# A change to a kernel

A Trainium2 kernel in raw Bass. Each change is traced through the code before it is run; then its result is given, and at the end why.

## The inputs

From the reference program:

~~~python
kernel_name = 'mk_decoder_preln_d1_seqx_r4_64c6d7'
~~~

The reference program's inputs, by name, type and shape:

~~~text
x: float32 [4, 512, 512]
itok_BxS_13_99985: int32 [4, 512]
ctx_2048: float32 [4, 512, 512]
L0_attn_Wq: float32 [512, 512]
L0_attn_bq: float32 [512]
L0_attn_Wk: float32 [512, 512]
L0_attn_bk: float32 [512]
L0_attn_Wv: float32 [512, 512]
L0_attn_bv: float32 [512]
L0_attn_Wo: float32 [512, 512]
L0_attn_bo: float32 [512]
L0_ffn_w_gate: float32 [2048, 512]
L0_ffn_w_up: float32 [2048, 512]
L0_ffn_w_down: float32 [512, 2048]
L0_ffn_ln_weight: float32 [2048]
~~~

## The kernel

This version passes the check below. Parts that the changes do not touch are left out, as marked.

~~~python
from contextlib import ExitStack
import numpy as np
import concourse.bass as bass
from concourse import mybir
F32, F32R, BF16, F16, I32 = mybir.dt.float32, mybir.dt.float32r, mybir.dt.bfloat16, mybir.dt.float16, mybir.dt.int32
ALU, ACT, AX = mybir.AluOpType, mybir.ActivationFunctionType, mybir.AxisListType
P = 128
BATCH, SEQ, D = 4, 512, 512
TOK = BATCH * SEQ
HEADS, HD = 16, 32
GH = P // HD
HG = HEADS // GH
# ... lines 13 to 22 stand in the diff
EXPERTS, VOCAB = 4, 25000
IDS_PER_EXPERT = VOCAB // EXPERTS
IDS = TOK // P
ROUTED_TILES = TOK // P + EXPERTS - 1
# ... lines 27 to 29 left out
ROUTE_COUNTED, ROUTE_STEPS = 10, 32
# ... lines 31 to 36 left out
CHK = F // FC
TILES = TOK // P
WCHUNKS = 4
CHUNK = D * F // P // WCHUNKS
# ... lines 41 to 45 left out
XQ_STEPS, HQ_STEPS = 3, 5
def attention_phase(nc, io, x1, slot_tokens, sh):
    xin = io["x"]
    with ExitStack() as ctx:
        def sb(name, shape, dt=F32):
            return ctx.enter_context(nc.sbuf_tensor(name, shape, dt))
        def ps(name, shape, dt=F32):
            return ctx.enter_context(nc.psum_tensor(name, shape, dt))
        def sem(name):
            return ctx.enter_context(nc.semaphore(name))
        ident, rows, expert_of = sh["ident"], sh["rows"], sh["expert_of"]
# ... lines 57 to 61 left out
        bq_sb, bk_sb = sb("bq_sb", [P, HG]), sb("bk_sb", [P, HG])
        bv_sb, bo_sb = sb("bv_sb", [P, D]), sb("bo_sb", [P, D])
        ident_bf = sb("ident_bf", [P, P], BF16)
        window_mask = sb("window_mask", [P, P], BF16)
        minus_half = sb("minus_half", [P, TT])
        one_col = sb("one_col", [P, 1])
        bn_st = sb("bn_st", [P, TT, 6])
        bn_mv = sb("bn_mv", [P, TT, 2])
# ... lines 70 to 77 stand in the diff
        norm = sb("norm", [P, SEQ])
        probs = sb("probs", [P, 2 * GH * SEQ + GH * BAND])
        sinks = sb("sinks", [P, GH, SINKS])
        sinks_T = sb("sinks_T", [GH * SINKS, 2, P])
        v_sinks = sb("v_sinks", [GH * SINKS, HG, GH * HD])
        aT_hi, aT_lo = sb("aT_hi", [P, HG, SEQ], F32R), sb("aT_lo", [P, HG, SEQ], F32R)
# ... lines 84 to 88 left out
        above = sb("above", [P, EXPERTS + 1, IDS])
        chosen = sb("chosen", [P, EXPERTS, IDS])
        in_row = sb("in_row", [P, EXPERTS, IDS])
        row_total = sb("row_total", [P, EXPERTS])
        before, ones = norm[:, 0:P], norm[:, P:2 * P]
# ... lines 94 to 102 left out
        slot = sb("slot", [P, IDS], I32)
# ... lines 104 to 110 left out
        reached = sb("reached", [P, EXPERTS - 1, ROUTED_TILES])
        expert_f = sb("expert_f", [P, ROUTED_TILES])
        s_ps = ps("s_ps", [P, GH, SEQ])
        pT_ps = ps("pT_ps", [P, 2, GH * P])
        pv_ps = ps("pv_ps", [P, SEQ])
        side_ps = ps("side_ps", [P, SEQ])
        w_loaded = {n: sem(f"w{n}_loaded") for n in "qkvo"}
        bias_loaded, wide_bias_loaded, biases_ready = sem("bias_loaded"), sem("wide_bias_loaded"), sem("biases_ready")
        consts_ready, w_hi_ready, w_lo_ready = sem("consts_ready"), sem("w_hi_ready"), sem("w_lo_ready")
# ... lines 120 to 126 stand in the diff
        sinks_gathered = sem("sinks_gathered")
        v_sinks_cleared, v_sinks_loaded = sem("v_sinks_cleared"), sem("v_sinks_loaded")
        v_moved, c_split, rows_clipped = sem("v_moved"), sem("c_split"), sem("rows_clipped")
        c_loaded = [sem(f"c_loaded{n}") for n in range(EXPERTS)]
        piece_loaded, piece_done = sem("piece_loaded"), sem("piece_done")
        ids_loaded, route, counted, route_consts = sem("ids_loaded"), sem("route"), sem("counted"), sem("route_consts")
        list_cleared, list_written, list_loaded = sem("list_cleared"), sem("list_written"), sem("list_loaded")
        scores_ready, max_ready, exp_done = sem("scores_ready"), sem("max_ready"), sem("exp_done")
# ... lines 135 to 141 left out
        def slots_of(qt):
            sink, kts, _ = blocks(qt)
            return kts[:2] + (["sink"] if sink else []) + kts[2:] + (["rinv"] if qt == TT - 1 else [])
        def width(qt):
            sink, kts, _ = blocks(qt)
            return SINKS * sink + P * len(kts)
        SLOTS = 4
# ... lines 149 to 156 stand in the diff
            return b * (GU * SLOTS) + (g * TT + qt) * SLOTS + k
        def copies_before(b, g, qt, k):
# ... lines 159 to 165 stand in the diff
        TURNED = {(1, 3): "X0", (2, 0): "X1", (2, 1): "X2", (2, 2): "X3"}
        def taken(b, name):
            return name not in LATE if b == 0 else name in LAST if b == BATCH - 1 else True
        def round_of(b, kinds):
            names = AHEAD if b < 0 else [n for n in IN_ROUND if taken(b, n)]
            return [n for n in names if n[0] in kinds]
        def nth(b, name, kinds="XQKVO"):
            return sum(len(round_of(r, kinds)) for r in range(-1, b)) + round_of(b, kinds).index(name) + 1
        def nth_in(b, g, name, kinds="XQKVO"):
            return nth(b if g else -1, name, kinds)
        def heads_of(g, name):
            return int(name[1]) + (HG if g >= 2 else 0)
        def projected(b, g, qt):
            name = PROJECTED[g].split()[qt]
            return None if name == "-" or (g and not taken(b, name)) else name
        def turned(b, g, qt):
# ... lines 182 to 188 stand in the diff
        stage = {"q": weights[0], "k": weights[1], "v": v_next, "o": xres}
        with nc.Block() as block:
            @block.sync
            def _(sp):
                for t in range(TT):
                    sp.dma_start(xn[:, t, :], xin[t * P:t * P + P, :]).then_inc(first_loaded[t], 16)
                for n in "qkvo":
                    sp.dma_start(stage[n][:], io[f"w{n}"].rearrange("(k p) n -> p k n", p=P)).then_inc(w_loaded[n], 16)
                    if n == "q":
                        sp.dma_start(tid[:], io["tid"].rearrange("(p t) one -> p (t one)", p=P)).then_inc(ids_loaded, 16)
                        sp.dma_start(bq_sb[:], io["bq"]).then_inc(bias_loaded, 16)
# ... lines 200 to 215 stand in the diff
                        sp.dma_start(v_sinks[SINKS * h:SINKS * h + SINKS, :, HD * h:HD * h + HD], heads[:, :, h, :])\
                            .then_inc(v_sinks_loaded, 16)
                def load_piece(b, n):
                    if b or n:
                        sp.wait_ge(piece_done, b * PIECES + n)
                    cols = slice(n % 2 * CHUNK // 2, n % 2 * CHUNK // 2 + CHUNK // 2)
                    sp.dma_start(w_piece[:], io["w_ffn"][bass.ds(b * WCHUNKS + n // 2, 1), :, cols].rearrange("one p n -> p (one n)"))\
                        .then_inc(piece_loaded, 16)
                def load_expert(n):
                    sp.dma_start((xn, v_next)[n % 2][:], io["c"][SPLIT_ORDER[n]].rearrange("(k p) n -> p k n", p=P))\
                        .then_inc(c_loaded[n], 16)
                def load_x(b):
                    sp.dma_start(xn[:], xin[b * SEQ:b * SEQ + SEQ, :].rearrange("(t p) d -> p t d", p=P)).then_inc(x_loaded, 16)
# ... lines 229 to 265 stand in the diff
                sp.dma_start(rows[:], slot_tokens.rearrange("(p s) one -> p (s one)", p=P)).then_inc(list_loaded, 16)
                batch(BATCH - 1, True)
                for t in range(TT):
                    sp.wait_ge(x1_ready, t + 1)
                    sp.dma_start(x1[(BATCH - 1) * SEQ + t * P:(BATCH - 1) * SEQ + t * P + P, :], xres[:, t, :]).then_inc(last_stored, 16)
                sp.wait_ge(last_stored, TT * 16)
                sp.wait_ge(list_loaded, 16)
            @block.gpsimd
            def _(pool):
                nc.gpsimd.memset(ident[:], 0.0).then_inc(consts_ready, 1)
                nc.gpsimd.memset(ident_bf[:], 0.0).then_inc(consts_ready, 1)
                nc.gpsimd.memset(window_mask[:], 0.0).then_inc(consts_ready, 1)
# ... lines 278 to 286 left out
                nc.gpsimd.memset(ones, 1.0).then_inc(route_consts, 1)
                nc.gpsimd.memset(before, 1.0).then_inc(route_consts, 1)
# ... lines 289 to 305 left out
                def split(b, g):
                    pool.wait_ge(attn_ready, b * HG + g + 1)
                    if g == HG:
                        pool.wait_ge(side_left, nth(b + 1, "O3"))
                    nc.gpsimd.tensor_tensor(aT_hi[:, g % HG, :], norm[:], one_col[:].to_broadcast([P, SEQ]), ALU.mult)\
                        .then_inc(attn_hi_ready, 1)
                    pool.wait_ge(attn_hi_ready, b * HG + g + 1)
                    nc.gpsimd.tensor_tensor(aT_lo[:, g % HG, :], norm[:], aT_hi[:, g % HG, :].bitcast(F32), ALU.subtract)\
                        .then_inc(attn_split, 1)
                rstds(0)
                pool.wait_ge(list_cleared, 16)
                pool.wait_ge(route, ROUTE_STEPS)
# ... lines 318 to 330 left out
                def expert_hi(n):
                    e = SPLIT_ORDER[n]
                    pool.wait_ge(c_loaded[n], 16)
                    if e != PLACE["v"]:
                        pool.wait_ge(side_done, nth(BATCH - 1, "K3"))
                    nc.gpsimd.tensor_tensor(place(sh["w_hi"], e), (xn, v_next)[n % 2][:],
                                            one_col[:].unsqueeze(2).to_broadcast([P, DK, D]), ALU.mult).then_inc(c_split, 1)
                def expert_lo(n):
                    e = SPLIT_ORDER[n]
                    pool.wait_ge(c_split, 2 * n + 1)
                    nc.gpsimd.tensor_tensor(place(sh["w_lo"], e), (xn, v_next)[n % 2][:], place(sh["w_hi"], e).bitcast(F32),
                                            ALU.subtract).then_inc(c_split, 1)
                def add_bo(b):
                    pool.wait_ge(wide_bias_loaded, 32)
# ... lines 345 to 376 left out
                split(b, 2)
# ... lines 378 to 380 left out
                split(b, 3)
            @block.scalar
            def _(act):
                nc.scalar.preload_act_table(ACT.Exp)
                def weight_hi(i, n):
                    act.wait_ge(w_loaded[n], 16)
                    nc.scalar.activation(w_hi[n][:], stage[n][:], ACT.Identity, scale=SCALE if n == "q" else 1.0)\
                        .then_inc(w_hi_ready, 1)
                def x_hi(r, t, bank):
# ... lines 390 to 411 stand in the diff
                    for h in (2 * s, 2 * s + 1):
                        nc.scalar.activation(weights[qt][:, h, at:at + width(qt)], s_ps[:, h, 0:width(qt)], ACT.Exp,
                                             bias=neg_max[:, qt % 2, h:h + 1],
                                             accum_out=sums[:, g % 2, qt, h:h + 1]).then_inc(exp_done, 1)
                def copy_slot(b, g, qt, k):
                    act.wait_ge(slot_transposed, slots_before(b, g, qt, k) + 1)
                    slot = slots_of(qt)[k]
                    if slot == "sink":
                        out, turned_p = sinks_T[:, QUERY_PLACE[qt] % 2, :], pT_ps[0:GH * SINKS, 0, 0:P]
                    else:
                        a, z = columns(qt, slot)
                        out, turned_p = weights[qt][:, :, a:z], pT_ps[:, 0, :].rearrange("p (h n) -> p h n", h=GH)
                    nc.scalar.activation(out, turned_p, ACT.Identity).then_inc(slot_copied[0], 1)
                def unit(b, g, qt, last):
                    nxt = (g, qt + 1) if qt + 1 < TT else (g + 1, 0)
                    more = not (last and nxt == (HG, 0))
                    copy_slot(b, g, qt, 0)
                    if more:
                        exps(b, *nxt, 0)
                        exps(b, *nxt, 1)
# ... lines 432 to 438 stand in the diff
                    if g and not last and qt % 2:
                        n = 2 * (g - 1) + qt // 2
                        act.wait_ge(piece_loaded, b * (16 * PIECES) + 16 * n + 16)
                        nc.scalar.activation(w_piece[:], w_piece[:], ACT.Abs,
# ... lines 443 to 450 stand in the diff
                    for g in range(1, HG if last else HG + 1):
                        for qt in range(TT):
                            unit(b, g, qt, last)
# ... lines 454 to 457 left out
            def _(dve):
# ... lines 459 to 464 left out
                def variance_of(b, t):
                    nc.vector.bn_aggr(bn_mv[:, t, :], bn_st[:, t, :]).then_inc(stats_done, 1)
                    dve.wait_ge(stats_done, b * TT + t + 1)
                    nc.vector.tensor_scalar(var_eps[:, t:t + 1], bn_mv[:, t, 1:2], LN_EPS, None, ALU.add).then_inc(eps_added, 1)
                def normalize(b, t):
                    dve.wait_ge(rstd_ready, b + 1)
                    nc.vector.tensor_scalar(xn[:, t, :], xn[:, t, :], bn_mv[:, t, 0:1], rstd[:, t:t + 1],
                                            ALU.subtract, ALU.mult).then_inc(xn_ready, 1)
                def weight_lo(i, n):
                    dve.wait_ge(w_hi_ready, i + 1)
                    nc.vector.scalar_tensor_tensor(w_lo[n][:], stage[n][:], SCALE if n == "q" else 1.0,
                                                   w_hi[n][:].bitcast(F32), ALU.mult, ALU.subtract).then_inc(w_lo_ready, 1)
                def x_lo(r, t, bank):
                    dve.wait_ge(side_hi, nth(r, f"X{t}", "XQK"))
# ... lines 479 to 489 stand in the diff
                def x1_of(b, t, bank, done):
                    dve.wait_ge(bo_added, b * TT + TT)
                    nc.vector.tensor_tensor(xres[:, t, :], bank, xres[:, t, :], ALU.add).then_inc(done, 1)
                done = [0]
                def then(instruction):
                    done[0] += 1
                    instruction.then_inc(route, 1)
                    dve.wait_ge(route, done[0])
# ... lines 498 to 509 left out
                nc.vector.tensor_scalar(bq_sb[:], bq_sb[:], SCALE, None, ALU.mult).then_inc(biases_ready, 1)
                dve.wait_ge(biases_ready, 1)
                weight_lo(2, "v")
                qk_lo(0, "Q", nth(-1, "Q0", "XQK"))
                qk_lo(0, "K", nth(-1, "K0", "XQK"), pT_ps[:, 0, :])
# ... lines 515 to 520 left out
                then(nc.vector.memset(above[:, EXPERTS, :], 0.0))
                for e in range(1, EXPERTS):
                    then(nc.vector.tensor_scalar(above[:, e, :], tid_f[:], float(e * IDS_PER_EXPERT), None, ALU.is_ge))
                then(nc.vector.tensor_tensor(chosen[:], above[:, 0:EXPERTS, :], above[:, 1:EXPERTS + 1, :], ALU.subtract))
                then(nc.vector.tensor_reduce(row_total[:], chosen[:], AX.X, ALU.add))
# ... lines 526 to 536 stand in the diff
                                            AX.X, ALU.max, negate=True).then_inc(max_ready, 1)
                def invert(b, g):
                    dve.wait_ge(exp_done, units_before(b, g + 1, 0) * GH)
                    if g:
                        dve.wait_ge(rinv_widened, b * HG + g)
                    nc.vector.reciprocal(rinv[:], sums[:, g % 2]).then_inc(rinv_ready, 1)
                def attn_of(b, g):
                    dve.wait_ge(slot_copied[1], copies_before(b, g, TT - 1, SLOTS - 1) + 1)
                    dve.wait_ge(heads_done, b * HG + g + 1)
                    nc.vector.tensor_tensor(norm[:], pv_ps[:], norm[:], ALU.mult).then_inc(attn_ready, 1)
                def copy_slot(b, g, qt, k):
                    slot = slots_of(qt)[k]
                    dve.wait_ge(slot_transposed, slots_before(b, g, qt, k) + 1)
                    if slot == "rinv":
                        nc.vector.tensor_copy(norm[:], pT_ps[:, 1, :]).then_inc(slot_copied[1], 1)
# ... lines 552 to 555 left out
                def unit(b, g, qt, last):
                    nxt = (g, qt + 1) if qt + 1 < TT else (g + 1, 0)
# ... lines 558 to 575 left out
                    if qt >= 2:
                        a, z = columns(qt, "sink")
                        dve.wait_ge(exp_done, units_before(b, g, qt) * GH + GH)
# ... lines 579 to 587 left out
                    if name and name[0] == "O":
                        dve.wait_ge(side_done, nth(b, name))
# ... lines 590 to 599 left out
                    if last and (g, qt) in BO_UNITS:
# ... lines 601 to 603 left out
                        nc.vector.tensor_tensor(xres[:, t, :], xres[:, t, :], bo_sb[:], ALU.add).then_inc(bo_added, 1)
                    if last and (g, qt) == (HG - 1, 2):
                        e = SPLIT_ORDER[-1]
                        dve.wait_ge(c_split, 2 * EXPERTS - 1)
                        nc.vector.tensor_tensor(place(sh["w_lo"], e), v_next[:], place(sh["w_hi"], e).bitcast(F32), ALU.subtract)\
                            .then_inc(c_split, 1)
                    if (g, qt) == (HG, 0):
                        dve.wait_ge(side_left, nth(b, "V3"))
                        nc.vector.tensor_copy(v_sb[:], v_next[:]).then_inc(v_moved, 1)
# ... lines 613 to 616 left out
                then(nc.vector.tensor_reduce(tiles_of[:], tile_full[:], AX.X, ALU.add))
                then(nc.vector.memset(first_tile[:], 0.0))
                then(nc.vector.tensor_tensor_scan(first_tile[:, 1:EXPERTS + 1], ones[:, 0:EXPERTS], tiles_of[:], 0.0,
                                                  ALU.mult, ALU.add))
                then(nc.vector.scalar_tensor_tensor(base[:], first_tile[:, 0:EXPERTS], float(P), counts[:, 0, :], ALU.mult, ALU.add))
                then(nc.vector.tensor_tensor(rank[:], in_row[:], base[:].unsqueeze(2).to_broadcast([P, EXPERTS, IDS]), ALU.add))
                then(nc.vector.scalar_tensor_tensor(rank[:], rank[:], -1.0, chosen[:], ALU.add, ALU.mult))
                then(nc.vector.tensor_reduce(slot_f[:], rank[:].rearrange("p e t -> p t e"), AX.X, ALU.add))
                then(nc.vector.tensor_copy(slot[:], slot_f[:]))
                then(nc.vector.tensor_scalar(slot_tile[:], slot[:], P.bit_length() - 1, None, ALU.arith_shift_right))
                then(nc.vector.tensor_scalar(slot_row[:], slot[:], P - 1, None, ALU.bitwise_and))
                then(nc.vector.scalar_tensor_tensor(slot_at[:], slot_row[:], float(ROUTED_TILES), slot_tile[:], ALU.mult, ALU.add))
                for e in range(1, EXPERTS):
                    then(nc.vector.tensor_scalar(reached[:, e - 1, :], tile_no_f[:], first_tile[:, e:e + 1], None, ALU.is_ge))
# ... lines 631 to 638 stand in the diff
                    for g in range(1, HG if last else HG + 1):
                        for qt in range(TT):
                            unit(b, g, qt, last)
                for b in range(BATCH - 1):
# ... lines 643 to 646 left out
                nc.vector.tensor_scalar(sh["rows_from"][:], rows[:], float(TOK - 1), None, ALU.min).then_inc(rows_clipped, 1)
                attn_of(b, HG - 1)
                for t in range(TT):
                    dve.wait_ge(o_projected, t + 1)
                    x1_of(b, t, s_ps[:, t, :], x1_ready)
            @block.tensor
            def _(pe):
# ... lines 654 to 662 left out
                def project(name, out, blocks_):
                    i = int(name[1])
                    rows, cols = slice(i * P, i * P + P), slice(i * P, i * P + P)
                    if name[0] == "O":
                        rows = place_of(i)
                    steps = []
                    for k in blocks_:
                        if name[0] in "QK":
                            n = name[0].lower()
                            steps.append(((w_hi[n][:, k, cols], w_lo[n][:, k, cols]), (xT_hi[:, k, :], xT_lo[:, k, :])))
                        elif name[0] == "V":
                            steps.append(((xT_hi[:, k, rows], xT_lo[:, k, rows]), (w_hi["v"][:, k, :], w_lo["v"][:, k, :])))
                        else:
                            steps.append(((aT_hi[:, k, rows], aT_lo[:, k, rows]), (w_hi["o"][:, k, :], w_lo["o"][:, k, :])))
                    return product(out, steps, blocks_[0] == 0, blocks_[-1] == DK - 1)
                def side(b, number, name):
                    pe.wait_ge(side_left, number - 1)
                    if name[0] == "X":
                        pe.wait_ge(xn_ready, (b + 1) * TT + int(name[1]) + 1)
                        transpose_x(int(name[1]), side_ps).then_inc(side_done, 1)
                    elif name == "O0":
                        pe.wait_ge(attn_split, (b + 1) * HG - 1)
                        project(name, side_ps[:], whole[:-1])
                        pe.wait_ge(attn_split, (b + 1) * HG)
# ... lines 687 to 713 stand in the diff
                        pe.wait_ge(slot_copied[k % 2], copies_before(b, g, qt, k))
                    if k == 0:
                        pe.wait_ge(exp_done, units_before(b, g, qt) * GH + GH)
                    if slot == "rinv":
                        pe.wait_ge(rinv_widened, b * HG + g + 1)
                        for t in range(TT):
                            last = nc.tensor.transpose(pT_ps[:, 1, place_of(t)], norm[:, t * P:t * P + P], ident[:])
                    elif slot == "sink":
                        pe.wait_ge(sinks_gathered, 2 * (b * HG + g) + qt - 1)
                        last = nc.tensor.transpose(pT_ps[0:GH * SINKS, 0, 0:P], sinks[:].rearrange("p h n -> p (h n)"), ident[:])
                    else:
                        a, z = columns(qt, slot)
                        for h in range(GH):
                            last = nc.tensor.transpose(pT_ps[:, k % 2, h * P:h * P + P], weights[qt][:, h, a:z], ident[:])
# ... lines 728 to 731 left out
                def attend(b, g, pair, slot, first, final):
# ... lines 733 to 735 left out
                    if slot == "sink":
                        pe.wait_ge(v_sinks_loaded, 16 * GH * (b + 1 + (g == HG)))
# ... lines 738 to 742 left out
                    for h in range(GH):
                        f = (g % HG * GH + h) * HD
                        p = PAIR[pair][:, :, h, a:z] if both else weights[pair][:, h, a:z]
                        last = nc.tensor.matmul(pv_ps[HD * h:HD * h + HD, to], v_sb[:, slot, f:f + HD], p,
                                                start=first, stop=final, tile_position=(0, HD * h))
                    return last
                def attend_pair(b, g, pair):
# ... lines 750 to 753 left out
                    slots = [2, 1, 3, "sink"] if pair else slots_of(pair)
                    for n, slot in enumerate(slots):
                        last = attend(b, g, pair, slot, n == 0, n + 1 == len(slots))
                    if pair:
                        last.then_inc(heads_done, 1)
# ... lines 759 to 766 stand in the diff
                    if name:
                        side(b, nth_in(b, g, name), name)
                    transpose_slot(b, g, qt, 2)
                    transpose_slot(b, g, qt, 3)
# ... lines 771 to 773 left out
                    if name:
                        side(b, nth(b, name), name)
                pe.wait_ge(consts_ready, 8)
                for t in range(TT):
                    pe.wait_ge(xn_ready, t + 1)
                    transpose_x(t, s_ps[:, t, :]).then_inc(side_done, 1)
                pe.wait_ge(side_left, nth(-1, "X3"))
                whole = list(range(DK))
                pe.wait_ge(w_lo_ready, 1)
# ... lines 783 to 804 stand in the diff
                    for g in range(1, HG if last else HG + 1):
                        for qt in range(TT):
                            unit(b, g, qt, last)
# ... lines 808 to 810 left out
                pe.wait_ge(exp_done, BATCH * GU * GH)
                pe.wait_ge(attn_split, BATCH * HG - 1)
                for t in range(TT):
                    project(f"O{t}", s_ps[:, t, :], whole[:-1])
                pe.wait_ge(attn_split, BATCH * HG)
                for t in range(TT):
                    project(f"O{t}", s_ps[:, t, :], whole[-1:]).then_inc(o_projected, 1)
def expert_phase(nc, io, x1, x2, sh):
    with ExitStack() as ctx:
        def sb(name, shape, dt=F32):
            return ctx.enter_context(nc.sbuf_tensor(name, shape, dt))
        def ps(name, shape, dt=F32):
            return ctx.enter_context(nc.psum_tensor(name, shape, dt))
        def sem(name):
            return ctx.enter_context(nc.semaphore(name))
        ident, rows, expert_of = sh["ident"], sh["rows"], sh["expert_of"]
# ... lines 827 to 867 left out
        assert sum(chunk_of(s) is not None for s in range(ROUTED_TILES)) == CHUNKS
        def one(s):
            return bass.ds(s, 1)
        with nc.Block() as block:
            @block.sync
            def _(sp):
                sp.wait_ge(gathered[1], 16)
                for n in range(CHUNKS):
                    if n >= STAGES:
                        sp.wait_ge(w_clipped, n - STAGES + 1)
                    sp.dma_start(w_stage[:, stage_of(n), :], io["w_ffn"][n]).then_inc(w_loaded[stage_of(n)], 16)
# ... lines 879 to 914 left out
            def _(act):
                nc.scalar.preload_act_table(ACT.Silu)
                def xT_hi_of(s):
                    act.wait_ge(xn_transposed, s + 1)
                    nc.scalar.activation(xT_hi[:], xT_ps[:], ACT.Identity).then_inc(xT_hi_ready, 1)
# ... lines 920 to 928 left out
                for s in range(ROUTED_TILES):
# ... lines 930 to 938 left out
                    nc.scalar.activation(aT_hi[:], aT_ps[:], ACT.Identity).then_inc(aT_hi_ready, 1)
            @block.vector
            def _(dve):
# ... lines 942 to 945 left out
                def variance_of(s):
# ... lines 947 to 949 left out
                    nc.vector.tensor_scalar(var_eps[:, h:h + 1], bn_mv[:, h, 1:2], LN_EPS, None, ALU.add).then_inc(eps_added, 1)
                def normalize(s):
                    h = s % 2
                    dve.wait_ge(rstd_ready, s + 1)
                    nc.vector.tensor_scalar(xn[:, h, :], xg[s], bn_mv[:, h, 0:1], rstd[:, h:h + 1],
                                            ALU.subtract, ALU.mult).then_inc(xn_ready, 1)
                def xT_lo_of(s):
                    dve.wait_ge(xT_hi_ready, s + 1)
                    nc.vector.tensor_tensor(xT_lo[:], xT_ps[:], xT_hi[:].bitcast(F32), ALU.subtract).then_inc(xT_lo_ready, 1)
                def x2_of(s):
                    dve.wait_ge(y_ready, s + 1)
                    nc.vector.tensor_tensor(xg[s], y_ps[:], xg[s], ALU.add).then_inc(x2_ready, 1)
                def clip(n):
                    tern = w_tern[:, n, :]
                    dve.wait_ge(w_shifted, n + 1)
                    nc.vector.tensor_scalar(tern, w_stage[:, stage_of(n), :], -ROUND, 1.0, ALU.add, ALU.min).then_inc(w_clipped, 1)
                    dve.wait_ge(w_clipped, n + 1)
                    nc.vector.tensor_scalar(tern, tern, -1.0, None, ALU.max).then_inc(w_ready, 1)
                nc.vector.tensor_reduce(abs_row[:], abs_sum[:].rearrange("p n w -> p w n"), AX.X, ALU.add).then_inc(row_summed, 1)
# ... lines 969 to 980 left out
                for s in range(ROUTED_TILES):
# ... lines 982 to 993 left out
                    nc.vector.tensor_tensor(aT_lo[:], aT_ps[:], aT_hi[:].bitcast(F32), ALU.subtract).then_inc(aT_lo_ready, 1)
# ... lines 995 to 1001 left out
            def _(pe):
# ... lines 1003 to 1009 left out
                def expert_product(out, hi, lo, first):
                    n = 0
                    for k in range(DK):
                        at = bass.ds(first + k, 1)
# ... lines 1014 to 1042 left out
def ffn_phase(nc, io, x2, y, sh):
    with ExitStack() as ctx:
        def sb(name, shape, dt=F32):
            return ctx.enter_context(nc.sbuf_tensor(name, shape, dt))
        def ps(name, shape, dt=F32):
            return ctx.enter_context(nc.psum_tensor(name, shape, dt))
        def sem(name):
            return ctx.enter_context(nc.semaphore(name))
# ... lines 1051 to 1099 left out
        HALF = F // HALVES
# ... lines 1101 to 1105 left out
        with nc.Block() as block:
            @block.sync
            def _(sp):
                for t in range(2):
                    sp.dma_start(xt[t], x2[t * P:t * P + P, :]).then_inc(x_loaded[t], 16)
                sp.dma_start(ln_w[:], io["ln_w"].to_broadcast([P, F])).then_inc(lnw_loaded, 16)
                for t in range(2, len(homes)):
                    sp.dma_start(xt[t], x2[t * P:t * P + P, :]).then_inc(x_loaded[t], 16)
                for t in range(TILES):
                    m = t % len(homes)
                    sp.wait_ge(x_loaded[m], t // len(homes) * 16 + 16)
                    sp.wait_ge(y_ready, t + 1)
                    sp.dma_start(y[t * P:t * P + P, :], xt[t]).then_inc(y_stored[m], 16)
                    if inside(t + len(homes)):
                        sp.wait_ge(y_stored[m], t // len(homes) * 16 + 16)
                        sp.dma_start(xt[t + len(homes)], x2[(t + len(homes)) * P:(t + len(homes)) * P + P, :]).then_inc(x_loaded[m], 16)
                for m in range(len(homes)):
                    sp.wait_ge(y_stored[m], 16 * len(range(m, TILES, len(homes))))
# ... lines 1124 to 1163 left out
            def _(act):
# ... lines 1165 to 1173 left out
                def xqT_of(t):
                    act.wait_ge(xq_transposed, t + 1)
                    nc.scalar.activation(xqT[:, t % 2], xT_ps[:], ACT.Identity, bias=minus_offset[:]).then_inc(xqT_ready, 1)
# ... lines 1177 to 1197 left out
                for t in range(TILES):
                    before = inside(t - 1)
# ... lines 1200 to 1221 left out
            def _(dve):
# ... lines 1223 to 1226 left out
                def variance_of(t):
# ... lines 1228 to 1231 left out
                    nc.vector.tensor_scalar(var_eps[:, i:i + 1], bn_mv[:, i, 1:2], LN_EPS, None, ALU.add).then_inc(eps_added, 1)
# ... lines 1233 to 1240 left out
                def scale_x(t):
                    at = t * XQ_STEPS
                    dve.wait_ge(xq_step, at + 1)
# ... lines 1244 to 1246 left out
                    dve.wait_ge(xq_step, at + 2)
                    nc.vector.reciprocal(x_inv[:], x_max127[:]).then_inc(xq_step, 1)
                def quantize_x(t):
# ... lines 1250 to 1252 left out
                    nc.vector.tensor_scalar(xq_big[:], xn[:], x_inv[:], CODE, ALU.mult, ALU.add).then_inc(xq_ready, 1)
# ... lines 1254 to 1264 left out
                def sum_squares(t):
                    dve.wait_ge(sq_ready, (t + 1) * HALVES)
                    nc.vector.tensor_reduce(h_ss[:], h_sq[:, t % 2, :], AX.X, ALU.add).then_inc(ss_ready, 1)
                    dve.wait_ge(ss_ready, t + 1)
                    nc.vector.tensor_scalar(h_var[:], h_ss[:], 1.0 / F, RMS_EPS, ALU.mult, ALU.add).then_inc(h_var_ready, 1)
                def scale_h(t):
                    i = t % 2
                    at = t * HQ_STEPS
                    dve.wait_ge(hw_max_ready, (t + 1) * HALVES)
                    nc.vector.tensor_reduce(h_top[:], hw_max[:, i, :], AX.X, ALU.max).then_inc(hq_step, 1)
                    dve.wait_ge(hq_step, at + 1)
                    dve.wait_ge(rms_ready, t + 1)
                    nc.vector.tensor_scalar(h_max[:], h_top[:], h_rms[:], Q_EPS, ALU.mult, ALU.max).then_inc(hq_step, 1)
                    dve.wait_ge(hq_step, at + 2)
# ... lines 1279 to 1281 left out
                    dve.wait_ge(hq_step, at + 4)
                    nc.vector.tensor_scalar(h_mul[:], h_inv[:], h_rms[:], QMAX, ALU.mult, ALU.mult).then_inc(hq_step, 1)
                def quantize_h(t):
                    i = t % 2
                    dve.wait_ge(hq_step, (t + 1) * HQ_STEPS)
                    for n in range(HALVES):
                        cols = slice(n * HALF, n * HALF + HALF)
# ... lines 1289 to 1292 left out
                def y_of(t):
                    dve.wait_ge(y_summed, t + 1)
                    nc.vector.scalar_tensor_tensor(xt[t], y_ps[:], y_scale[:, t % 2:t % 2 + 1], xt[t],
                                                   ALU.mult, ALU.add).then_inc(y_ready, 1)
# ... lines 1297 to 1342 left out
            def _(pe):
# ... lines 1344 to 1349 left out
                def gate_up(t, c):
                    cols = slice(c * CHK, c * CHK + CHK)
# ... lines 1352 to 1379 left out
                for t in range(TILES):
                    before = inside(t - 1)
# ... lines 1382 to 1451 left out
~~~

## The check

Each version is built for the chip and then run in the instruction-level simulator with its race detector on. The run must end, and the outputs must be finite and agree with the reference within bounds. A version can fail by a data race, a semaphore race, a deadlock, NaN or inf, wrong values, a read of memory that it has not written, or a refusal by the build. The simulator fills memory that was never written with NaN and refuses most reads of bytes that still belong to an earlier tile.

## Change 1, to the kernel above

~~~diff
--- before.py
+++ after.py
@@ -13,10 +13,10 @@
 DK = D // P
 TT = SEQ // P
 UNITS = HG * TT
-KST = 3 * HD
 SINKS = 4
 SCALE = HD ** -0.5
 BAND = SINKS + 3 * P
+KEYS = 2 * (SINKS + 2 * P)
 QUERY_PLACE = (0, 1, 3, 2)
 BANNED = -1e30
 LN_EPS = 1e-5
@@ -70,8 +70,8 @@
         var_eps, rstd = sb("var_eps", [P, TT]), sb("rstd", [P, TT])
         xT_hi, xT_lo = w_hi["x"], w_lo["x"]
         v_sb = sb("v_sb", [P, TT, D])
-        qk_parts = sb("qk_parts", [P, 4, SEQ], F32R)
-        qk_stack = [sb(f"qk_stack{i}", [KST, GH, 2, SEQ], F32R) for i in range(2)]
+        q_hi, q_lo = sb("q_hi", [P, HG, SEQ], F32R), sb("q_lo", [P, HG, SEQ], F32R)
+        k_hi, k_lo = sb("k_hi", [P, HG, KEYS], F32R), sb("k_lo", [P, HG, KEYS], F32R)
         neg_max = sb("neg_max", [P, 2, GH])
         sums = sb("sums", [P, 2, TT, GH])
         rinv = sb("rinv", [P, TT, GH])
@@ -120,7 +120,6 @@
         first_loaded = [sem(f"first_loaded{t}") for t in range(TT)]
         x_loaded, xres_loaded = sem("x_loaded"), sem("xres_loaded")
         x1_stored, last_stored = sem("x1_stored"), sem("last_stored")
-        stacked = [sem("stacked0"), sem("stacked1")]
         stats_step, stats_done, eps_added = sem("stats_step"), sem("stats_done"), sem("eps_added")
         rstd_ready, xn_ready = sem("rstd_ready"), sem("xn_ready")
         side_done, side_hi, side_left = sem("side_done"), sem("side_hi"), sem("side_left")
@@ -149,8 +148,10 @@
         assert all(len(slots_of(qt)) == SLOTS for qt in range(TT))
         GU = HG * TT
         def columns(qt, slot):
-            at = (BAND - width(qt) if qt >= 2 else 0) if slot == "sink" else P * slot - (P - SINKS if qt >= 2 else 0)
-            return at, at + (SINKS if slot == "sink" else P)
+            if slot == "sink":
+                return P, P + SINKS
+            at = P * slot if qt < 2 else 0 if slot == 1 else P * slot - (P - SINKS)
+            return at, at + P
         def place_of(qt):
             return slice(QUERY_PLACE[qt] * P, QUERY_PLACE[qt] * P + P)
         def slots_before(b, g, qt, k):
@@ -159,7 +160,7 @@
             return b * (GU * SLOTS // 2) + (g * TT + qt) * (SLOTS // 2) + k // 2
         def units_before(b, g, qt):
             return b * GU + g * TT + qt
-        AHEAD = "X0 X1 X2 X3 Q0 K0 V0 V1 V2 Q1 K1 V3 Q2 K2".split()
+        AHEAD = "X0 X1 X2 X3 Q0 K0 Q1 K1 V0 V1 V2 V3 Q2 K2".split()
         IN_ROUND = "O2 O3 Q3 K3 X0 V0 X1 V1 X2 V2 X3 Q0 K0 V3 Q1 K1 O0 Q2 K2 O1".split()
         LATE, LAST = ("O2", "O3"), ("O2", "O3", "Q3", "K3")
         PROJECTED = ("V3 Q2 K2 -", "O2 O3 Q3 K3", "V0 V1 V2 Q0", "K0 V3 Q1 K1", "O0 Q2 K2 O1")
@@ -182,7 +183,15 @@
             return TURNED.get((g, qt)) if b < BATCH - 1 else None
         def batch_of(b, name):
             return b - 1 if name in LATE else b
-        STACK_INC = 16 * 3 * GH
+        def keys_projected(b, g):
+            return nth(b if g >= HG - 1 else b - 1, f"K{g % HG}")
+        def in_key_order(keys):
+            return keys.rearrange("p (u n) -> p u n", u=2)[:, :, SINKS:]
+        def key_columns(keys, rows, g, qt):
+            if qt < 2:
+                return in_key_order(keys[rows, g, :])
+            return keys[rows, g, KEYS - width(qt):KEYS]
+        v_banks = (pT_ps[:, 0, :], pT_ps[:, 1, :], side_ps[:])
         PAIR = {0: probs[:, 0:2 * GH * SEQ].rearrange("p (u h n) -> p u h n", u=2, h=GH),
                 2: probs[:, 2 * GH * (SEQ - BAND // 2):].rearrange("p (u h n) -> p u h n", u=2, h=GH)}
         weights = {qt: PAIR[qt // 2 * 2][:, QUERY_PLACE[qt] % 2] for qt in range(TT)}
@@ -200,16 +209,8 @@
                         sp.dma_start(bk_sb[:], io["bk"]).then_inc(bias_loaded, 16)
                 for t, n in ((bv_sb, "bv"), (bo_sb, "bo")):
                     sp.dma_start(t[:], io[n].to_broadcast([P, D])).then_inc(wide_bias_loaded, 16)
-                def stack(b, g, k_number):
-                    sp.wait_ge(side_left, k_number)
-                    for part, (q_part, k_part) in enumerate(((0, 2), (1, 2), (0, 3))):
-                        for h in range(GH):
-                            sp.dma_start(qk_stack[g % 2][HD * part:HD * part + HD, h, :, :].bitcast(F32),
-                                         qk_parts[HD * h:HD * h + HD, q_part:k_part + 1:k_part - q_part, :].bitcast(F32))\
-                                .then_inc(stacked[g % 2], 16)
                 sp.wait_ge(route_consts, 6)
                 sp.dma_start(slot_tokens.rearrange("(p s) one -> p (s one)", p=P), no_token[:]).then_inc(list_cleared, 16)
-                stack(0, 0, nth(-1, "K0"))
                 def place_sinks():
                     for h in range(GH):
                         heads = v_sb[0:SINKS, 0, :].rearrange("p (g h d) -> p g h d", g=HG, h=GH)
@@ -229,37 +230,30 @@
                 def batch(b, last):
                     if last:
                         load_expert(1)
-                        stack(b, 3, nth(b, "K3"))
                         for n in range(2, EXPERTS):
                             sp.wait_ge(c_split, 2 * (n - 1))
                             load_expert(n)
                     else:
-                        load_piece(b, 1)
-                        stack(b, 3, nth(b, "K3"))
-                        load_piece(b, 2)
-                        load_piece(b, 3)
-                        stack(b, 4, nth(b, "K0"))
-                        load_piece(b, 4)
+                        for n in range(1, 5):
+                            load_piece(b, n)
+                        sp.wait_ge(side_left, nth(b, "X3"))
                         if b + 2 < BATCH:
                             load_x(b + 2)
                         else:
                             load_expert(0)
                         load_piece(b, 5)
-                        stack(b, 5, nth(b, "K1"))
                         load_piece(b, 6)
                         sp.wait_ge(v_moved, b + 1)
                         place_sinks()
                         load_piece(b, 7)
-                        stack(b + 1, 2, nth(b, "K2"))
                         if b + 2 < BATCH:
                             load_piece(b + 1, 0)
+                load_piece(0, 0)
+                sp.wait_ge(side_left, nth(-1, "X3"))
+                load_x(1)
                 sp.wait_ge(v_sinks_cleared, 1)
                 sp.wait_ge(side_left, nth(-1, "V0"))
                 place_sinks()
-                load_x(1)
-                load_piece(0, 0)
-                stack(0, 1, nth(-1, "K1"))
-                stack(0, 2, nth(-1, "K2"))
                 for b in range(BATCH - 1):
                     batch(b, False)
                 sp.wait_ge(list_written, 16 * IDS)
@@ -390,22 +384,27 @@
                     act.wait_ge(side_done, nth(r, f"X{t}"))
                     nc.scalar.activation(xT_hi[:, :, t * P:t * P + P], bank.rearrange("p (k c) -> p k c", k=DK),
                                          ACT.Identity).then_inc(side_hi, 1)
-                def qk_hi(b, g, n, number, bank=side_ps[:]):
-                    j = "QK".index(n)
+                def qk_hi(g, n, number, bank=side_ps[:]):
+                    at = g % HG
                     act.wait_ge(side_done, number)
-                    if g and j == 0:
-                        act.wait_ge(stacked[(g - 1) % 2], b * 2 * STACK_INC + ((g - 1) // 2 + 1) * STACK_INC)
-                    nc.scalar.activation(qk_parts[:, 2 * j, :], bank, ACT.Identity,
-                                         bias=(bq_sb, bk_sb)[j][:, g % HG:g % HG + 1]).then_inc(side_hi, 1)
+                    if n == "Q":
+                        nc.scalar.activation(q_hi[:, at, :], bank, ACT.Identity, bias=bq_sb[:, at:at + 1]).then_inc(side_hi, 1)
+                    else:
+                        nc.scalar.activation(in_key_order(k_hi[:, at, :]), bank.rearrange("p (u n) -> p u n", u=2), ACT.Identity,
+                                             bias=bk_sb[:, at:at + 1])
+                        nc.scalar.activation(k_hi[:, at, KEYS // 2:KEYS // 2 + SINKS], bank[:, 0:SINKS], ACT.Identity,
+                                             bias=bk_sb[:, at:at + 1]).then_inc(side_hi, 1)
                 weight_hi(0, "q")
                 for t in range(TT):
                     x_hi(-1, t, s_ps[:, t, :])
                 weight_hi(1, "k")
                 weight_hi(2, "v")
                 act.wait_ge(biases_ready, 1)
-                qk_hi(0, 0, "Q", nth(-1, "Q0"))
-                qk_hi(0, 0, "K", nth(-1, "K0"), pT_ps[:, 0, :])
+                qk_hi(0, "Q", nth(-1, "Q0"))
+                qk_hi(0, "K", nth(-1, "K0"), pT_ps[:, 0, :])
                 weight_hi(3, "o")
+                qk_hi(1, "Q", nth(-1, "Q1"), pT_ps[:, 1, :])
+                qk_hi(1, "K", nth(-1, "K1"))
                 def exps(b, g, qt, s):
                     act.wait_ge(max_ready, units_before(b, g, qt) * 2 + s + 1)
                     at = BAND - width(qt) if qt >= 2 else 0
@@ -432,7 +431,7 @@
                     copy_slot(b, g, qt, 2)
                     name = projected(b, g, qt)
                     if name and name[0] in "QK":
-                        qk_hi(b, heads_of(g, name), name[0], nth_in(b, g, name))
+                        qk_hi(heads_of(g, name), name[0], nth_in(b, g, name))
                     name = turned(b, g, qt)
                     if name:
                         x_hi(b, int(name[1]), side_ps[:])
@@ -443,8 +442,6 @@
                                              accum_out=abs_sum[:, n, bass.ds(b, 1)]).then_inc(piece_done, 1)
                 exps(0, 0, 0, 0)
                 exps(0, 0, 0, 1)
-                qk_hi(0, 1, "Q", nth(-1, "Q1"))
-                qk_hi(0, 1, "K", nth(-1, "K1"), pT_ps[:, 1, :])
                 for qt in range(TT):
                     unit(0, 0, qt, False)
                 def batch(b, last):
@@ -479,11 +476,19 @@
                     nc.vector.tensor_tensor(xT_lo[:, :, t * P:t * P + P], bank.rearrange("p (k c) -> p k c", k=DK),
                                             xT_hi[:, :, t * P:t * P + P].bitcast(F32), ALU.subtract).then_inc(side_left, 1)
                 def qk_lo(g, n, hi_number, bank=side_ps[:]):
-                    j = "QK".index(n)
+                    at = g % HG
                     dve.wait_ge(side_hi, hi_number)
-                    nc.vector.scalar_tensor_tensor(qk_parts[:, 2 * j + 1, :], bank, (bq_sb, bk_sb)[j][:, g % HG:g % HG + 1],
-                                                   qk_parts[:, 2 * j, :].bitcast(F32), ALU.add, ALU.subtract)\
-                        .then_inc(side_left, 1)
+                    if n == "Q":
+                        nc.vector.scalar_tensor_tensor(q_lo[:, at, :], bank, bq_sb[:, at:at + 1], q_hi[:, at, :].bitcast(F32),
+                                                       ALU.add, ALU.subtract).then_inc(side_left, 1)
+                    else:
+                        nc.vector.scalar_tensor_tensor(in_key_order(k_lo[:, at, :]), bank.rearrange("p (u n) -> p u n", u=2),
+                                                       bk_sb[:, at:at + 1], in_key_order(k_hi[:, at, :]).bitcast(F32),
+                                                       ALU.add, ALU.subtract)
+                        sinks_at = slice(KEYS // 2, KEYS // 2 + SINKS)
+                        nc.vector.scalar_tensor_tensor(k_lo[:, at, sinks_at], bank[:, 0:SINKS], bk_sb[:, at:at + 1],
+                                                       k_hi[:, at, sinks_at].bitcast(F32), ALU.add, ALU.subtract)\
+                            .then_inc(side_left, 1)
                 def v_of(r, t, bank, out):
                     dve.wait_ge(side_done, nth(r, f"V{t}"))
                     nc.vector.tensor_tensor(out[:, t, :], bank, bv_sb[:], ALU.add).then_inc(side_left, 1)
@@ -526,11 +531,10 @@
                 for e in range(EXPERTS):
                     then(nc.vector.tensor_tensor_scan(in_row[:, e, :], ones[:, 0:IDS], chosen[:, e, :], 0.0, ALU.mult, ALU.add))
                 weight_lo(3, "o")
+                qk_lo(1, "Q", nth(-1, "Q1", "XQK"), pT_ps[:, 1, :])
+                qk_lo(1, "K", nth(-1, "K1", "XQK"))
                 dve.wait_ge(counted, 1)
                 then(nc.vector.tensor_copy(counts[:], pv_ps[:, 0:2 * EXPERTS].rearrange("p (n e) -> p n e", n=2)))
-                dve.wait_ge(wide_bias_loaded, 32)
-                for t in range(TT - 1):
-                    v_of(-1, t, s_ps[:, t, :], v_sb)
                 def maxima(b, g, qt, s):
                     dve.wait_ge(scores_ready, units_before(b, g, qt) * 2 + s + 1)
                     nc.vector.tensor_reduce(neg_max[:, qt % 2, 2 * s:2 * s + 2], s_ps[:, 2 * s:2 * s + 2, 0:width(qt)],
@@ -631,8 +635,9 @@
                 then(nc.vector.tensor_reduce(expert_f[:], reached[:].rearrange("p e t -> p t e"), AX.X, ALU.add))
                 then(nc.vector.tensor_scalar(expert_of[:], expert_f[:], float(DK), None, ALU.mult))
                 assert done[0] == ROUTE_STEPS
-                qk_lo(1, "Q", nth(-1, "Q1", "XQK"))
-                qk_lo(1, "K", nth(-1, "K1", "XQK"), pT_ps[:, 1, :])
+                dve.wait_ge(wide_bias_loaded, 32)
+                for t, bank in enumerate(v_banks):
+                    v_of(-1, t, bank, v_sb)
                 for qt in range(TT):
                     unit(0, 0, qt, False)
                 def batch(b, last):
@@ -687,27 +692,27 @@
                         project(name, side_ps[:], whole[-1:]).then_inc(side_done, 1)
                     else:
                         project(name, side_ps[:], whole).then_inc(side_done, 1)
-                def scores(b, g, qt, s):
+                def scores(b, g, qt):
                     sink, kts, masked = blocks(qt)
-                    at = SINKS * sink
-                    st = qk_stack[g % 2]
-                    if qt == 0 and s == 0:
-                        pe.wait_ge(stacked[g % 2], b * 2 * STACK_INC + (g // 2 + 1) * STACK_INC)
-                    if (g, qt) == (0, 0):
-                        pe.wait_ge(side_left, nth(-1, f"V{s + 1}"))
-                    else:
-                        pe.wait_ge(exp_done, units_before(b, g, qt) * GH - GH + 2 * s + 2)
-                    for h in (2 * s, 2 * s + 1):
-                        q = st[:, h, 0, qt * P:qt * P + P]
-                        last = nc.tensor.matmul(s_ps[:, h, at:width(qt)], q, st[:, h, 1, kts[0] * P:SEQ],
-                                                start=True, stop=not (sink or masked))
-                        if sink:
-                            last = nc.tensor.matmul(s_ps[:, h, 0:SINKS], q, st[:, h, 1, 0:SINKS], start=False, stop=not masked)
-                        if masked:
-                            free = 0 if sink else SINKS
-                            last = nc.tensor.matmul(s_ps[:, h, at + free:at + P], ident_bf[:], window_mask[:, free:P],
-                                                    start=False, stop=True)
-                    last.then_inc(scores_ready, 1)
+                    if qt == 0:
+                        pe.wait_ge(side_left, keys_projected(b, g))
+                    if units_before(b, g, qt):
+                        pe.wait_ge(exp_done, units_before(b, g, qt) * GH)
+                    cols = slice(qt * P, qt * P + P)
+                    for n, (q, k) in enumerate(((q_hi, k_hi), (q_hi, k_lo), (q_lo, k_hi))):
+                        for h in range(GH):
+                            rows = slice(HD * h, HD * h + HD)
+                            last = nc.tensor.matmul(s_ps[:, h, 0:width(qt)], q[rows, g % HG, cols], key_columns(k, rows, g % HG, qt),
+                                                    start=(n == 0), stop=(n == 2 and not masked), tile_position=(HD * h, 0))
+                    if not masked:
+                        last.then_inc(scores_ready, 2)
+                        return
+                    at = SINKS if qt == TT - 1 else 0
+                    free = SINKS if qt == 1 else 0
+                    for h in range(GH):
+                        last = nc.tensor.matmul(s_ps[:, h, at + free:at + P], ident_bf[:], window_mask[:, free:P], start=False, stop=True)
+                        if h % 2:
+                            last.then_inc(scores_ready, 1)
                 def transpose_slot(b, g, qt, k):
                     slot = slots_of(qt)[k]
                     if copies_before(b, g, qt, k):
@@ -759,8 +764,7 @@
                 def unit(b, g, qt, last):
                     nxt = (g, qt + 1) if qt + 1 < TT else (g + 1, 0)
                     if not (last and nxt == (HG, 0)):
-                        scores(b, *nxt, 0)
-                        scores(b, *nxt, 1)
+                        scores(b, *nxt)
                     transpose_slot(b, g, qt, 0)
                     transpose_slot(b, g, qt, 1)
                     name = projected(b, g, qt)
@@ -783,22 +787,20 @@
                 project("Q0", side_ps[:], whole).then_inc(side_done, 1)
                 pe.wait_ge(w_lo_ready, 2)
                 project("K0", pT_ps[:, 0, :], whole).then_inc(side_done, 1)
+                project("Q1", pT_ps[:, 1, :], whole).then_inc(side_done, 1)
+                pe.wait_ge(side_left, nth(-1, "Q0"))
+                project("K1", side_ps[:], whole).then_inc(side_done, 1)
+                pe.wait_ge(route, ROUTE_COUNTED)
+                nc.tensor.matmul(pv_ps[:, 0:EXPERTS], before, row_total[:], start=True, stop=True)
+                nc.tensor.matmul(pv_ps[:, EXPERTS:2 * EXPERTS], ones, row_total[:], start=True, stop=True).then_inc(counted, 1)
+                scores(0, 0, 0)
                 pe.wait_ge(w_lo_ready, 3)
-                for t in range(TT - 1):
-                    project(f"V{t}", s_ps[:, t, :], whole).then_inc(side_done, 1)
-                    if t == 1:
-                        pe.wait_ge(route, ROUTE_COUNTED)
-                        nc.tensor.matmul(pv_ps[:, 0:EXPERTS], before, row_total[:], start=True, stop=True)
-                        nc.tensor.matmul(pv_ps[:, EXPERTS:2 * EXPERTS], ones, row_total[:], start=True, stop=True)\
-                            .then_inc(counted, 1)
-                scores(0, 0, 0, 0)
-                scores(0, 0, 0, 1)
-                pe.wait_ge(side_left, nth(-1, "Q0"))
-                project("Q1", side_ps[:], whole).then_inc(side_done, 1)
-                project("K1", pT_ps[:, 1, :], whole).then_inc(side_done, 1)
+                for t, (bank, left) in enumerate(zip(v_banks, ("K0", "Q1", "K1"))):
+                    pe.wait_ge(side_left, nth(-1, left))
+                    project(f"V{t}", bank, whole).then_inc(side_done, 1)
                 pe.wait_ge(w_lo_ready, 4)
                 pe.wait_ge(route, ROUTE_COUNTED + 1)
-                pe.wait_ge(side_left, nth(-1, "K1"))
+                pe.wait_ge(side_left, nth(-1, "V1"))
                 for qt in range(TT):
                     unit(0, 0, qt, False)
                 def batch(b, last):
~~~

### Trace

1. The diff, hunk by hunk.
 - Constants: `KST` goes, `KEYS = 2 * (SINKS + 2 * P)` = 520 arrives.
 - Buffers: `qk_parts` and `qk_stack` become `q_hi/q_lo [P,4,512]` and `k_hi/k_lo [P,4,520]`; the `stacked` semaphores go.
 - `columns`: the sink moves to 128..131.
 - `AHEAD`: Q1 K1 move before V0.
 - Helpers `keys_projected`, `in_key_order`, `key_columns` and `v_banks` arrive.
 - sync: the `stack` DMAs go; `load_x` waits on X3; `load_piece(0,0)` comes earlier.
 - scalar and vector: `qk_hi/qk_lo` write the new buffers, K in two instructions; Q1/K1 come earlier; `v_of` comes after routing.
 - tensor: `scores` does all heads, K=32, row tiles, three products; startup is reordered.

2. Space. The old buffers took 4·512·4 + 2·(4·2·512·4) = 40960 bytes per partition. The new take 2·8192 + 2·8320 = 33024. SBUF use falls.

3. Key layout. `in_key_order` splits 520 into two halves of 260 and skips 4 of each. Keys 0..255 sit at 4..259, keys 256..511 at 264..519. The second K write, `k_hi[:, at, KEYS // 2:KEYS // 2 + SINKS]`, puts keys 0..3 at 260..263. Columns 0..3 are never written. Does any matmul read them? For qt 0 and 1, `in_key_order` skips them. The old `kts[0] * P:SEQ` and the assertion of four slots give widths 512, 512, 388, 260. For qt=2 the slice is 132..519; for qt=3 it is 260..519. No NaN is read.

4. Does the score order match `columns`? At qt=2 the scores are key block 1 (0..127), sinks (128..131), block 2 (132..259), block 3 (260..387). `columns` gives slot 1 at 0, sink at 128, slot 2 at 256-124 = 132, slot 3 at 260. At qt=3 the scores are sinks, block 2, block 3, and `exps` stores them from `BAND - width(qt)` = 128: sinks 128..131, block 2 at 132, block 3 at 260. Both agree, so pair reads over `PAIR[2]` use one set of columns.

5. Mask. The first banded block starts at score column 0 for qt=1 and 2, and at 4 for qt=3; `at = SINKS if qt == TT - 1 else 0`. `free` stays 4 only at qt=1, where block 0 holds the sinks. `blocks` is left out, but the old `free = 0 if sink else SINKS` gives the same for qt 1 to 3. This holds if qt=0 is unmasked, which those lines do not print; a window whose oldest block is masked makes qt=0 unmasked.

6. Operand legality. Q and K slices start at partitions 0, 32, 64, 96 on both operands, and `tile_position=(HD * h, 0)` matches, as the Trainium skill's TensorE page demands. The output is 128 partitions by at most 512 fp32, one bank per head. A moving `[32,2,256]` against a flat output has a precedent in `attend`, where `p = PAIR[pair][:, :, h, a:z]`. Both operands are F32R and are written as F32R by ACT or DVE. DVE's K op has one PSUM and one SBUF tensor input, shapes `[P,2,256]` throughout.

7. Do row tiles collide in PSUM? The skill's PSUM page says different row tiles may not write the same bank at once. Head h always writes bank h from row tile h, so the concurrent tiles use four different banks. The mask matmul into bank h uses all 128 rows, and matmuls start and complete in program order. `start=(n == 0)` clears only its own bank, so no other head's partial sum is lost.

8. `scores_ready`. An unmasked unit adds 2 on its last matmul; a masked one adds 1 at h=1 and 1 at h=3. Maxima wait for `2u + s + 1`. With u=0: 2 satisfies both 1 and 2. With u=1: 3 arrives after heads 0 and 1, and 4 after all. PE alone increments it, in order. An engine increment of 2 departs from the usual 1; the skill's "compute semaphores by 1" is given next to DMA's 16, and whether 2 is refused is not shown. A small risk remains.

9. Two K instructions with one increment. ACT writes the 512 keys without increment and the 4 sinks with `side_hi`. The skill calls ACT and DVE strict FIFO, and the increment fires when the second completes. The first starts earlier and is far longer; could it be unfinished? FIFO order puts it ahead, and the two writes are disjoint with no read between them. DVE's pair has the same form, also releasing the PSUM bank through the second. How the race detector credits the first is the residual doubt; no line shows a fault.

10. Startup counts. New `AHEAD`: X0..X3 = 1..4, Q0 5, K0 6, Q1 7, K1 8, V0 9, V1 10, V2 11, V3 12, Q2 13, K2 14. PE increments `side_done` in that order. DVE leaves X, Q0, K0, Q1, K1, then V0..V2: the same order. The "XQK" numbers for `side_hi` are 7 and 8 for Q1 and K1, matching ACT.

11. Startup banks. Q0 in `side_ps`, K0 in `pT_ps` 0, Q1 in `pT_ps` 1, K1 in `side_ps` after `side_left` ≥ 5. V0 waits 6, V1 waits 7, V2 waits 8, each the previous tenant's release. The first unit waits for 10, so V0 and V1 are out of `pT_ps`; `side` for V3 waits 11, so V2 is out of `side_ps`. `scores(0,0,0)` writes `s_ps` after X3 was left (4).

12. Startup deadlock? PE reaches the counting matmuls after K1, which needs only Q0 left. DVE reaches `counted` after `qk_lo` K1, which needs ACT's K1, which needs PE's K1. PE then issues scores, and V0..V2 need `w_lo_ready` 3 and releases 6, 7, 8, all before `counted` on DVE. ACT's `exps` waits on maxima, which PE's scores feed. No cycle.

13. Steady state: is a key set ready? `scores(b,3,0)` issues in unit (2,3), K3 was projected in (1,3). `scores(b,4,0)` issues in (3,3), K0 in (3,0). `scores(b,5,0)` issues in (4,3), K1 in (3,3). `scores(b,2,0)` issues in (1,3) with K2 from round b-1. `keys_projected` returns exactly these rounds; each has been projected earlier.

14. Overwrites. Q0 for the next batch is projected in (2,3), after the last scores of group 0; Q1 in (3,2), Q2 in (4,1), Q3 in (1,2) of the next batch are likewise later. ACT waits `side_done`, DVE waits `side_hi`, and PE completes in order, so the old reads are done. `stacked` protected only the removed buffers.

15. sync. `load_x(1)` overwrites `xn` after `side_left` ≥ 4, when X0..X3 are transposed. In a batch it waits for that round's X3. Pieces 1 to 4 precede that wait and need `piece_done` up to 4, while ACT's piece n=4 in (3,1) needs piece 4 loaded before it: satisfied. `load_piece(0, 0)` now runs without V0's wait; the declaration of `w_piece` is left out, though `stage` does not name it. `place_sinks` still waits V0 = 9.

16. Expert loads. `load_expert(1)` overwrites `v_next`; `v_moved` ≥ 3 in batch 2 covers its last copy. `load_expert(0)` reuses `xn` after X3 of round 2.

17. Weighing: no certain fault. The riskiest new access is PE's read of `k_hi/k_lo`, closed by `pe.wait_ge(side_left, keys_projected(b, g))`. Remaining doubts are the unincremented first K write and the increment of 2. A pass is forecast.

Verdict before the run: it passes the check (chance of passing: 78 in 100).

### Result

The version passed the check. It also gave the right result on a Trainium2 chip.

## Why change 1 passed

A near version failed with a data race:

~~~text
PsumBankConflict: PSUM bank conflict (core 0): PE WRITE(s_ps) and the earlier Activation READ(s_ps) both use PSUM bank 0, partitions 0-31, and nothing orders them: the earlier instruction is Activation instruction #138 and engine PE is only synchronized with Activation instructions through #137.
Prior Instruction I-636 : ACT Activation wait:S[max_ready]>=35 out=[dt.float32@probs_set+2048:[[5648, 128], [1, 512]], dt.float32@sums_set+4:[[32, 128], [1, 1]]] in=[dt.float32@s_ps_set:[[2048, 128], [1, 512]], dt.float32@neg_max_set+4:[[8, 128], [1, 1]], 1, 0] func=ActivationFunctionType.Exp  update:S[exp_done]++1
[cut]
~~~

From that version to this one:

~~~diff
--- before.py
+++ after.py
@@ -185,5 +185,5 @@
             return b - 1 if name in LATE else b
         def keys_projected(b, g):
-            return nth(b if g == HG - 1 else b - 1, f"K{g}")
+            return nth(b if g >= HG - 1 else b - 1, f"K{g % HG}")
         def in_key_order(keys):
             return keys.rearrange("p (u n) -> p u n", u=2)[:, :, SINKS:]
@@ -703,5 +703,5 @@
                         for h in range(GH):
                             rows = slice(HD * h, HD * h + HD)
-                            last = nc.tensor.matmul(s_ps[:, h, 0:width(qt)], q[rows, g, cols], key_columns(k, rows, g, qt),
+                            last = nc.tensor.matmul(s_ps[:, h, 0:width(qt)], q[rows, g % HG, cols], key_columns(k, rows, g % HG, qt),
                                                     start=(n == 0), stop=(n == 2 and not masked), tile_position=(HD * h, 0))
                     if not masked:
@@ -765,5 +765,5 @@
                     nxt = (g, qt + 1) if qt + 1 < TT else (g + 1, 0)
                     if not (last and nxt == (HG, 0)):
-                        scores(b, *nxt) if nxt[0] < HG else scores(b + 1, 0, 0)
+                        scores(b, *nxt)
                     transpose_slot(b, g, qt, 0)
                     transpose_slot(b, g, qt, 1)
~~~

The near version broke the reuse of the four `s_ps` banks. PE may overwrite a bank only after ACT's exponentials of the preceding unit have read it. That rests on `pe.wait_ge(exp_done, units_before(b, g, qt) * GH)`, whose threshold must name the unit really being scored, as `scores(b, *nxt)` does.

The near version used `scores(b, *nxt) if nxt[0] < HG else scores(b + 1, 0, 0)`. For b=0 and nxt (4,0), (4,1), (4,2) and (4,3) alike it scores unit 16, waiting for `exp_done` 64. In the message, `max_ready` 35 = 17·2+0+1: head 0 of unit 17, that is (0,4,1). The conflicting PE write is likely the call made from unit (4,1), where nxt is (4,2). It waits for 64; the passing call waits for 18·4 = 72.

Passing g=HG needs the rest of that diff: `g % HG` in the buffer indices, and `f"K{g % HG}"` with `g >= HG - 1` in `keys_projected`.

The rule comes from the message and the PSUM page: two engines on one bank and quadrant must be ordered. On a chip that page gives error 1004 and bad reads; no chip run of the near version is shown.

The trace in hindsight. The forecast was right. Step 13 came nearest: it followed g=4 and g=5 through `keys_projected` and the rounds agree on recount. It covered only the keys; no step checked the `exp_done` threshold that guards `s_ps` from unit to unit, which is where the near version failed, so the verdict was only partly earned. Step 17 named the key read as the riskiest access.

The result settles the increment of 2 in step 8 and the first K write without an increment in step 9, for this kernel. Step 5 guessed that qt=0 is unmasked, since `blocks` is left out; step 15 rested on the unprinted `w_piece`.

To carry over. When a loop's group index runs past the last group into the next batch, work out for every qt which unit the call names and what semaphore value its bank-reuse wait then asks for, besides checking that its inputs are ready.
